# A change to a kernel

A Trainium2 kernel in raw Bass. Each change is traced through the code before it is run; then its result is given, and at the end why.

## The inputs

From the reference program:

~~~python
kernel_name = 'mk_metaformer_d1_conv_nchw384_r4_fc019b'
~~~

The reference program's inputs, by name, type and shape:

~~~text
x: float32 [1, 96, 48, 48]
L0_conv_w_qkv: float32 [288, 96]
L0_conv_b_qkv: float32 [288]
L0_conv_w_dw: float32 [288, 1, 3, 3]
L0_conv_b_dw: float32 [288]
L0_conv_w_proj: float32 [96, 96]
L0_conv_b_proj: float32 [96]
L0_conv_temperature: float32 [8, 1, 1]
L0_conv_a1: float32 [1]
L0_conv_a2: float32 [1]
L0_conv_a3: float32 [1]
L0_conv_a4: float32 [1]
L0_ffn_gate_w: float32 [96, 4]
L0_ffn_gate_b: float32 [4]
L0_ffn_w1: float32 [4, 96, 384]
L0_ffn_b1: float32 [4, 384]
L0_ffn_w2: float32 [4, 384, 96]
L0_ffn_b2: float32 [4, 96]
~~~

## The kernel

This version passes the check below. Parts that the changes do not touch are left out, as marked.

~~~python
import concourse.bass as bass
from concourse import mybir
from contextlib import ExitStack
F32 = mybir.dt.float32
F32R = mybir.dt.float32r
BF16 = mybir.dt.bfloat16
I32 = mybir.dt.int32
ALU = mybir.AluOpType
ACT = mybir.ActivationFunctionType
AX = mybir.AxisListType
C = 96
IMG = 48
TOK = IMG * IMG
POOL = IMG // 2
PIX = POOL * POOL
PAD = POOL + 2
HEADS = 8
DH = C // HEADS
KEEP = (DH // 2, DH * 2 // 3, DH * 3 // 4, DH * 4 // 5)
E = 4
HID = 4 * C
HT = HID // 128
NH = E * HT
CH = 384
NCH = TOK // CH
TPC = CH // 128
NT = TOK // 128
# ... lines 28 to 34 stand in the diff
HP = PIX // 2
P_QKV = 0
# ... lines 37 to 43 stand in the diff
P_B2 = P_A + 4
P_END = P_B2 + E
K_ID = 0
K_BLK = K_ID + 128
# ... lines 48 to 55 stand in the diff
        def sb(name, shape, dt=F32):
            return ctx.enter_context(nc.sbuf_tensor(name, shape, dt))
        def sem(name):
            return ctx.enter_context(nc.semaphore(name))
        psum = ctx.enter_context(nc.psum_tensor("psum", [128, 8 * BANK], F32))
        def bank(b, rows=C, cols=BANK, at=0):
            return psum[0:rows, b * BANK + at:b * BANK + at + cols]
        xs = sb("xs", [C, TOK])
        pars = sb("pars", [C + 1, P_END])
        cst = sb("cst", [128, K_END])
        ident = cst[:, K_ID:K_ID + 128]
        ident_b = sb("ident_b", [128, 128], BF16)
        sel_b = sb("sel_b", [128, E * C], BF16)
        sels = sb("sels", [3 * E, E * C])
        gate_r = sb("gate_r", [C + 1, 2 * E], F32R)
        w1s = sb("w1s", [C + 1, E * HID])
        w1_hi = sb("w1_hi", [C + 1, E * HID], F32R)
        w1_lo = sb("w1_lo", [C + 1, E * HID], F32R)
        w2s = sb("w2s", [128, NH * C])
        w2_hi = sb("w2_hi", [128, NH * C], F32R)
        w2_lo = sb("w2_lo", [128, NH * C], F32R)
        xT = sb("xT", [128, NT * C])
# ... lines 78 to 100 stand in the diff
        sc_blk = sb("sc_blk", [C, C])
        sc = sb("sc", [C, DH])
        nmax = sb("nmax", [C, 1])
        ex = sb("ex", [C, DH])
        above = sb("above", [C, DH * DH])
        equal = sb("equal", [C, DH * DH])
        rank = sb("rank", [C, DH])
# ... lines 108 to 113 stand in the diff
        go = sb("go", [C, PIX])
        pr = sb("pr", [C, PIX])
        g8 = sb("g8", [128, NT * 2 * E])
        vprod = sb("vprod", [C, 2 * PIX])
        gs = sb("gs", [128, NT * E])
        gm = sb("gm", [128, NT])
        ge = sb("ge", [128, NT * E])
# ... lines 121 to 123 left out
        gparts = sb("gparts", [128, NT * 3 * E], BF16)
        gateT = sb("gateT", [128, TOK], BF16)
        gb = sb("gb", [C, 2 * CH])
        hf = sb("hf", [128, 2 * 2 * CH])
        h_hi = sb("h_hi", [128, HB * 2 * CH], F32R)
        h_lo = sb("h_lo", [128, HB * 2 * CH], F32R)
        yg = sb("yg", [C, 2 * CH])
        x_in = sem("x_in")
        xt_in = [sem(f"xt_in{i}") for i in range(2)]
# ... lines 133 to 149 stand in the diff
        kconv_done, k_ready = sem("kconv_done"), sem("k_ready")
        qtap_done, qconv_done = sem("qtap_done"), sem("qconv_done")
        vprod_done, v_ready = sem("vprod_done"), sem("v_ready")
        ssq_done, rnorm_done = sem("ssq_done"), sem("rnorm_done")
        qkT_done, qkT_copied = sem("qkT_done"), sem("qkT_copied")
        rk_spread, score_done = sem("rk_spread"), sem("score_done")
# ... lines 156 to 163 stand in the diff
        l1_done, gelu_done, h_split, l2_done = sem("l1_done"), sem("gelu_done"), sem("h_split"), sem("l2_done")
        gb_done, gb_copied, y_gated, acc_done = sem("gb_done"), sem("gb_copied"), sem("y_gated"), sem("acc_done")
        out_done = sem("out_done")
        block = ctx.enter_context(nc.Block())
        def padded(g):
            return pooled[:, g * PAD * PAD:(g + 1) * PAD * PAD].rearrange("p (a b) -> p a b", b=PAD)
        def tap(g, t, r0=0, rows=POOL):
            dy, dx = divmod(t, 3)
# ... lines 172 to 177 stand in the diff
        def _(sp):
            hw = NT // 2 * C
            sp.dma_start(xT[:, 0:hw], xt[:, 0:hw]).then_inc(xt_in[0], 16)
            sp.dma_start(pars[:, :], par).then_inc(par_in, 16)
            sp.dma_start(w1s[0:C, :].rearrange("p (e h) -> p e h", e=E),
                         w1.rearrange("e d h -> d e h")).then_inc(w1_in, 16)
            sp.dma_start(w1s[C:C + 1, :], b1).then_inc(w1_in, 16)
            sp.dma_start(w2s[:, :].rearrange("p (j d) -> p j d", d=C),
                         w2.rearrange("e (t p) d -> p (e t) d", p=128)).then_inc(w2_in, 16)
            with sp.Fori(0, NCH) as c:
                sp.wait_ge(acc_done, c * E + E)
                sp.dma_start(out[:, bass.ds(c * CH, CH)], cols(xs, c)).then_inc(out_done, 16)
# ... lines 190 to 230 stand in the diff
                    if e:
                        pool.wait_ge(acc_done, c * E + e)
                    pool.tensor_tensor(cols(xs, c), cols(xs, c), cols(yg, e % 2), ALU.add).then_inc(acc_done, 1)
        @block.scalar
        def _(act):
            hw = NT // 2 * C
            act.dma_start(cst[:, :], const).then_inc(cst_in, 16)
            act.dma_start(xT[:, hw:], xt[:, hw:]).then_inc(xt_in[1], 16)
            act.dma_start(sels[:, :], sel).then_inc(sel_in, 16)
            act.dma_start(xs[:, :], x).then_inc(x_in, 16)
# ... lines 241 to 252 stand in the diff
                                   bias=pars[0:C, P_BDW + 2:P_BDW + 3]).then_inc(vprod_done, 1)
                else:
                    if t >= 3:
# ... lines 256 to 283 stand in the diff
                act.wait_ge(av_done, b + 1)
                act.activation(go[:, b * HP:(b + 1) * HP], bank(6 + b, cols=HP), ACT.Gelu).then_inc(gelu_o, 1)
            for b in range(2):
# ... lines 287 to 306 stand in the diff
                    if not (first and p < 2):
                        act.wait_ge(h_split, 2 * (c * NPAIR + p - 1))
                    act.activation(cols(hf, p % 2, 2 * CH).rearrange("p (j n) -> p j n", n=CH),
# ... lines 310 to 316 stand in the diff
                            act.activation(gateT[0:3 * E, b * 768:(b + 1) * 768],
# ... lines 318 to 324 stand in the diff
            with act.Fori(1, NCH) as c:
                chunk(c)
            for q in range(NPAIR - LAG, NPAIR):
                gates(NCH - 1, q)
        @block.vector
        def _(dve):
            chain = [0]
            def link(ins):
# ... lines 333 to 345 stand in the diff
                    z = slice(half * NT // 2, (half + 1) * NT // 2)
                    for k in tiles:
                        ready(k)
                        ins = dve.bn_stats(stats[:, k * 6:(k + 1) * 6], src(k))
                    link(ins)
                    for k in tiles:
                        ins = dve.bn_aggr(mv[:, 2 * k:2 * k + 2], stats[:, k * 6:(k + 1) * 6])
# ... lines 353 to 377 stand in the diff
                for b in range(2):
                    o = grid(qkc[:, b * HP:(b + 1) * HP])
                    i = tap(0, t, b * POOL // 2, POOL // 2)
                    if t == 0:
                        ins = dve.tensor_scalar(o, i, w, pars[0:C, P_BDW:P_BDW + 1], ALU.mult, ALU.add)
                    else:
                        dve.wait_ge(qtap_done, 2 * (t - 1) + b + 1)
                        ins = dve.scalar_tensor_tensor(o, i, w, o, ALU.mult, ALU.add)
# ... lines 386 to 392 stand in the diff
            link(dve.tensor_tensor(rk_blk[:, :], bank(1, cols=C), cst[0:C, K_BLK:K_BLK + C], ALU.mult))
            dve.wait_ge(score_done, 1)
            link(dve.scalar_tensor_tensor(sc_blk[:, :], bank(0, cols=C), rqt[:, 0:1], rk_blk[:, :], ALU.mult, ALU.mult))
            link(dve.tensor_reduce(sc[:, :], sc_blk[:, :].rearrange("p (h d) -> p d h", d=DH), AX.X, ALU.add))
            dve.tensor_reduce(nmax[:, :], sc[:, :], AX.X, ALU.max, negate=True).then_inc(nmax_done, 1)
# ... lines 398 to 404 left out
            link(dve.tensor_reduce(rank[:, :], sq3(above), AX.X, ALU.add))
            dve.wait_ge(exp_done, 1)
            for i, k in enumerate(KEEP):
                ins = dve.scalar_tensor_tensor(kept[:, i * DH:(i + 1) * DH], rank[:, :], float(k), ex[:, :],
                                               ALU.is_lt, ALU.mult, accum_out=ksum[:, i:i + 1])
# ... lines 410 to 419 stand in the diff
                              ALU.mult).then_inc(att_ready, 1)
# ... lines 421 to 447 stand in the diff
                link(dve.reciprocal(gm[:, :], gm[:, :]))
                link(dve.tensor_tensor(g3(gs), g3(ge), per_e(gm), ALU.mult))
                g4 = lambda t: t[:, :].rearrange("p (t i j) -> p t i j", i=E, j=E)
                gother = g3(gs).unsqueeze(2).broadcast_to([128, NT, E, E])
                gown = g3(gs).unsqueeze(3).broadcast_to([128, NT, E, E])
# ... lines 453 to 460 left out
                link(dve.tensor_scalar(gm[:, :], gm[:, :], 1e-9, None, ALU.add))
                link(dve.reciprocal(gm[:, :], gm[:, :]))
                link(dve.tensor_tensor(g3(gate), g3(gate), per_e(gm), ALU.mult))
                part = gparts[:, :].rearrange("p (t k e) -> p t k e", k=3, e=E)
                link(dve.tensor_copy(part[:, :, 0], g3(gate)))
# ... lines 466 to 481 stand in the diff
                    dve.wait_ge(gelu_done, n + 1)
                    if not (first and p < HB):
                        dve.wait_ge(l2_done, 2 * (n - HB + 1))
                    h = cols(hf, p % 2, 2 * CH)
                    hi, lo = cols(h_hi, p % HB, 2 * CH), cols(h_lo, p % HB, 2 * CH)
# ... lines 487 to 496 stand in the diff
            with dve.Fori(1, NCH) as c:
                chunk(c)
            for q in range(NPAIR - LAG, NPAIR):
# ... lines 500 to 534 stand in the diff
                    at = g * PIX + b * HP + t * C
                    ins = pe.transpose(bank(4 + 2 * g + b, cols=C, at=t * C), qkc[:, at:at + C], ident[0:C, 0:C])
                ins.then_inc(qkT_done, 1)
            pe.wait_ge(pool_done, 18)
# ... lines 539 to 555 stand in the diff
            pe.wait_ge(v_ready, 8)
            for b in range(2):
                pe.matmul(bank(6 + b, cols=HP), attT[:, :], vc[:, b * HP:(b + 1) * HP],
                          start=True, stop=True).then_inc(av_done, 1)
            for b in range(2):
# ... lines 561 to 634 stand in the diff
            for q in range(NPAIR - LAG, NPAIR):
                second_product(NCH - 1, q)
def _constants():
    import numpy as np
# ... lines 639 to 681 left out
~~~

## The check

Each version is built for the chip and then run in the instruction-level simulator with its race detector on. The run must end, and the outputs must be finite and agree with the reference within bounds. A version can fail by a data race, a semaphore race, a deadlock, NaN or inf, wrong values, a read of memory that it has not written, or a refusal by the build. The simulator fills memory that was never written with NaN and refuses most reads of bytes that still belong to an earlier tile.

## Change 1, to the kernel above

~~~diff
--- before.py
+++ after.py
@@ -28,7 +28,9 @@
 HALF = NCH // 2
 NPAIR = NH // 2
 LAG = 2
-GATE_STEP = 2
+IDLE = (0, 0, 0, 0, 0, 0, 0, 0)
+BY_SCALAR = (1, 4)
+QKV_BANKS = (0, 1, 2, 3, 6, 7)
 HB = 3
 BANK = 512
 TB = PIX // C
@@ -37,7 +39,8 @@
 P_PROJ = P_QKV + 3 * C
 P_GATE = P_PROJ + C
 P_DW = P_GATE + E
-P_BDW = P_DW + 27
+P_SPLIT = P_DW + 27
+P_BDW = P_SPLIT
 P_BPROJ = P_BDW + 3
 P_TEMP = P_BPROJ + 1
 P_A = P_TEMP + 1
@@ -48,8 +51,11 @@
 K_TRI = K_BLK + C
 K_TRIE = K_TRI + DH * DH
 K_END = K_TRIE + E * E
-def last_pair(e):
-    return (HT * e + HT - 1) // 2
+QKV_ORDER = [(g, c) for half in range(2) for g in (2, 1, 0) for c in range(half * HALF, (half + 1) * HALF)]
+def finished(q, first):
+    if first:
+        return {3: (0, 1), 4: (2,), 5: (3,)}.get(q, ())
+    return tuple(e for e in range(E) if (HT * e + HT - 1) // 2 == q)
 def build(nc, x, xt, par, b1, w1, w2, const, sel, out):
     ctx = ExitStack()
     with ctx:
@@ -78,23 +84,32 @@
         xnT = sb("xnT", [128, NT * C])
         stats = sb("stats", [128, NT * 6])
         mv = sb("mv", [128, NT * 2])
-        xn = sb("xn", [C + 1, TOK])
+        xn = sb("xn", [C, TOK])
         xn_hi = sb("xn_hi", [C + 1, TOK], F32R)
         xn_lo = sb("xn_lo", [C + 1, TOK], F32R)
         var = sb("var", [128, NT])
         seed = sb("seed", [128, NT])
         nhalf = sb("nhalf", [128, NT])
         newton = sb("newton", [128, NT])
+        newton2 = sb("newton2", [128, NT])
+        nmr = sb("nmr", [128, NT])
         pooled = sb("pooled", [C, 3 * PAD * PAD])
         qkc = sb("qkc", [C, 2 * PIX])
         qkT = sb("qkT", [C, 2 * PIX])
         vc = sb("vc", [C, PIX])
-        diag = sb("diag", [C, 9 * C])
+        par_hi = sb("par_hi", [C + 1, P_SPLIT], F32R)
+        par_lo = sb("par_lo", [C + 1, P_SPLIT], F32R)
+        diag_hi = sb("diag_hi", [C, 9 * C], F32R)
+        diag_lo = sb("diag_lo", [C, 9 * C], F32R)
+        kp_hi = sb("kp_hi", [C, PAD * PAD], F32R)
+        kp_lo = sb("kp_lo", [C, PAD * PAD], F32R)
+        idle_b = sb("idle_b", [128, BANK], BF16)
         sqj = sb("sqj", [C, PIX])
         ssq = sb("ssq", [C, 2])
         n2 = sb("n2", [C, 2])
         n2h = sb("n2h", [C, 2])
         n2t = sb("n2t", [C, 2])
+        n2u = sb("n2u", [C, 2])
         rnorm = sb("rnorm", [C, 2])
         rqt = sb("rqt", [C, 1])
         rk_blk = sb("rk_blk", [C, C])
@@ -108,6 +123,7 @@
         kept = sb("kept", [C, 4 * DH])
         ksum = sb("ksum", [C, 4])
         coef = sb("coef", [C, 4])
+        scaled = sb("scaled", [C, 4 * DH])
         att = sb("att", [C, DH])
         att_blk = sb("att_blk", [C, C])
         attT = sb("attT", [C, C])
@@ -133,17 +149,17 @@
         sel_in = sem("sel_in")
         par_in, cst_in, w1_in, w2_in = sem("par_in"), sem("cst_in"), sem("w1_in"), sem("w2_in")
         ones_set = sem("ones_set")
-        rows_set = sem("rows_set")
+        idle_set = sem("idle_set")
+        par_split = sem("par_split")
+        kp_split = sem("kp_split")
         lastrow_set = sem("lastrow_set")
         ident_set = sem("ident_set")
         diag_set = sem("diag_set")
         sel_set = sem("sel_set")
         w_split = sem("w_split")
         dve_chain = sem("dve_chain")
-        act_chain = sem("act_chain")
-        pool_chain = sem("pool_chain")
         ln = [{n: sem(f"ln{i}_{n}") for n in
-               ("stats", "normed", "turned", "xn")} for i in range(2)]
+               ("rstd", "by_vector", "by_scalar", "turned", "hi", "lo")} for i in range(2)]
         x2T_done = sem("x2T_done")
         gate_split = sem("gate_split")
         qkv_done, pool_done = sem("qkv_done"), sem("pool_done")
@@ -156,8 +172,7 @@
         nmax_done, exp_done = sem("nmax_done"), sem("exp_done")
         att_ready, attT_done, attT_copied = sem("att_ready"), sem("attT_done"), sem("attT_copied")
         av_done, gelu_o, proj_done, proj_ready = sem("av_done"), sem("gelu_o"), sem("proj_done"), sem("proj_ready")
-        x2_ready = sem("x2_ready")
-        split_hi, split_lo = sem("split_hi"), sem("split_lo")
+        x2_ready = [sem("x2_ready_vector"), sem("x2_ready_gpsimd")]
         gscore_done, gscore_copied, gsub_done, gexp_done, gparts_done = (
             sem("gscore_done"), sem("gscore_copied"), sem("gsub_done"), sem("gexp_done"), sem("gparts_done"))
         gT_done, gT_copied = sem("gT_done"), sem("gT_copied")
@@ -172,6 +187,15 @@
             return padded(g)[:, r0 + dy:r0 + dy + rows, dx:dx + POOL]
         def grid(ap):
             return ap.rearrange("p (a b) -> p a b", b=POOL)
+        def turn_bank(i, c):
+            return c % 2 if i == 1 and c < HALF else 4 + c % 2
+        def tap_of(t, ap, b):
+            dy, dx = divmod(t, 3)
+            r = b * POOL // 2 + dy
+            return ap[:, :].rearrange("p (a b) -> p a b", b=PAD)[:, r:r + POOL // 2, dx:dx + POOL]
+        def x2_views(b, y):
+            xv = xs[:, b * TOK // 2:(b + 1) * TOK // 2].rearrange("p (a y b x) -> p y a b x", y=2, b=POOL, x=2)
+            return xv[:, y], grid(pr[:, b * HP:(b + 1) * HP]).unsqueeze(3).broadcast_to([C, POOL // 2, POOL, 2])
         def cols(ap, c, n=CH):
             return ap[:, bass.ds(c * n, n)]
         @block.sync
@@ -190,41 +214,58 @@
             sp.wait_ge(out_done, 16 * NCH)
         @block.gpsimd
         def _(pool):
-            chain = [0]
-            def link(ins):
-                chain[0] += 1
-                ins.then_inc(pool_chain, 1)
-                pool.wait_ge(pool_chain, chain[0])
+            def low(dst, src, hi, done):
+                return pool.tensor_tensor(dst, src, hi.bitcast(F32), ALU.subtract).then_inc(done, 1)
             pool.memset(pooled[:, :], 0.0).then_inc(ones_set, 1)
-            pool.memset(gateT[:, :].bitcast(F32), 0.0).then_inc(ones_set, 1)
-            pool.wait_ge(par_in, 16)
-            pool.wait_ge(cst_in, 16)
-            for t in range(9):
-                pool.tensor_scalar(diag[:, t * C:(t + 1) * C], ident[0:C, 0:C],
-                                   pars[0:C, P_DW + 9 + t:P_DW + 10 + t], None, ALU.mult).then_inc(diag_set, 1)
-            pool.memset(sel_b[:, :].bitcast(F32), 0.0).then_inc(sel_set, 1)
-            pool.wait_ge(sel_set, 1)
-            pool.wait_ge(sel_in, 16)
-            pool.tensor_copy(sel_b[0:3 * E, :], sels[:, :]).then_inc(sel_set, 1)
-            pool.wait_ge(sel_set, 2)
-            pool.wait_ge(gate_split, 1)
-            pool.tensor_tensor(gate_r[:, E:2 * E], pars[:, P_GATE:P_GATE + E], gate_r[:, 0:E].bitcast(F32),
-                               ALU.subtract).then_inc(gate_split, 1)
-            pool.wait_ge(gate_split, 2)
+            pool.wait_ge(ones_set, 1)
             pool.memset(xn_hi[C:C + 1, :].bitcast(F32), 1.0).then_inc(lastrow_set, 1)
             pool.memset(xn_lo[C:C + 1, :].bitcast(F32), 0.0).then_inc(lastrow_set, 1)
             pool.wait_ge(lastrow_set, 2)
+            pool.wait_ge(par_in, 16)
+            pool.wait_ge(par_split, 1)
+            low(par_lo[:, :], pars[:, 0:P_SPLIT], par_hi[:, :], par_split)
+            pool.wait_ge(par_split, 2)
+            pool.wait_ge(cst_in, 16)
+            for c in range(NCH):
+                pool.wait_ge(ln[0]["hi"], c + 1)
+                low(cols(xn_lo, c)[0:C], cols(xn, c), cols(xn_hi, c)[0:C], ln[0]["lo"])
+                for t in range(3 * c, 3 * c + 3):
+                    src, dst = ((par_hi, diag_hi), (par_lo, diag_lo))[t // 9]
+                    w = P_DW + 9 + t % 9
+                    pool.tensor_scalar(dst[:, t % 9 * C:(t % 9 + 1) * C], ident[0:C, 0:C],
+                                       src[0:C, w:w + 1].bitcast(F32), None, ALU.mult).then_inc(diag_set, 1)
+            pool.wait_ge(kp_split, 1)
+            low(kp_lo[:, :], pooled[:, PAD * PAD:2 * PAD * PAD], kp_hi[:, :], kp_split)
             for t in range(1, 9):
                 pool.wait_ge(vprod_done, t + 1)
                 if t >= 2:
                     pool.wait_ge(v_ready, t - 1)
                 pool.tensor_tensor(vc[:, :], vc[:, :], vprod[:, (t % 2) * PIX:(t % 2 + 1) * PIX],
                                    ALU.add).then_inc(v_ready, 1)
-            pool.wait_ge(v_ready, 8)
             pool.wait_ge(w_split, 2)
-            pool.tensor_tensor(w1_lo[:, :], w1s[:, :], w1_hi[:, :].bitcast(F32), ALU.subtract).then_inc(w_split, 1)
-            pool.tensor_tensor(w2_lo[:, :], w2s[:, :], w2_hi[:, :].bitcast(F32), ALU.subtract).then_inc(w_split, 1)
+            low(w1_lo[:, :], w1s[:, :], w1_hi[:, :], w_split)
+            pool.wait_ge(w_split, 3)
+            low(w2_lo[:, :], w2s[:, :], w2_hi[:, :], w_split)
             pool.wait_ge(w_split, 4)
+            pool.wait_ge(gate_split, 1)
+            low(gate_r[:, E:2 * E], pars[:, P_GATE:P_GATE + E], gate_r[:, 0:E], gate_split)
+            pool.wait_ge(gate_split, 2)
+            pool.wait_ge(x_in, 16)
+            pool.wait_ge(proj_ready, 2)
+            for y in range(2):
+                xv, pv = x2_views(1, y)
+                pool.tensor_tensor(xv, xv, pv, ALU.add).then_inc(x2_ready[1], 1)
+            for c in range(NCH):
+                pool.wait_ge(ln[1]["hi"], c + 1)
+                low(cols(xn_lo, c)[0:C], cols(xn, c), cols(xn_hi, c)[0:C], ln[1]["lo"])
+            pool.wait_ge(ln[1]["lo"], NCH)
+            pool.memset(gateT[:, :].bitcast(F32), 0.0).then_inc(ones_set, 1)
+            pool.memset(sel_b[:, :].bitcast(F32), 0.0).then_inc(sel_set, 1)
+            pool.wait_ge(sel_set, 1)
+            pool.wait_ge(ones_set, 2)
+            pool.wait_ge(sel_in, 16)
+            pool.tensor_copy(sel_b[0:3 * E, :], sels[:, :]).then_inc(sel_set, 1)
+            pool.wait_ge(sel_set, 2)
             for c in range(NCH):
                 for e in range(E):
                     pool.wait_ge(y_gated, c * E + e + 1)
@@ -241,12 +282,26 @@
             act.wait_ge(cst_in, 16)
             act.activation(ident_b[:, :], ident, ACT.Copy).then_inc(ident_set, 1)
             act.wait_ge(par_in, 16)
+            act.activation(par_hi[:, :], pars[:, 0:P_SPLIT], ACT.Copy).then_inc(par_split, 1)
             act.activation(gate_r[:, 0:E], pars[:, P_GATE:P_GATE + E], ACT.Copy).then_inc(gate_split, 1)
-            for c in range(NCH):
-                act.wait_ge(ln[0]["turned"], c + 1)
-                act.activation(cols(xn, c)[0:C], bank(4 + c % 2, cols=CH), ACT.Copy).then_inc(ln[0]["xn"], 1)
-            act.wait_ge(pool_done, 6)
-            for t in range(9):
+            def normalise(i, c, src):
+                act.wait_ge(ln[i]["rstd"], c // HALF + 1)
+                for k in range(c * TPC, (c + 1) * TPC):
+                    act.activation(xnT[:, k * C:(k + 1) * C], src(k), ACT.Identity, scale=seed[:, k:k + 1],
+                                   bias=nmr[:, k:k + 1]).then_inc(ln[i]["by_scalar"], 1)
+            def take(i, c):
+                act.wait_ge(ln[i]["turned"], c + 1)
+                act.activation(cols(xn_hi, c)[0:C], bank(turn_bank(i, c), cols=CH), ACT.Copy)
+                act.activation(cols(xn, c), bank(turn_bank(i, c), cols=CH), ACT.Copy).then_inc(ln[i]["hi"], 1)
+            for half in range(2):
+                normalise(0, BY_SCALAR[half], lambda k: xT[:, k * C:(k + 1) * C])
+                for c in range(half * HALF, (half + 1) * HALF):
+                    take(0, c)
+            act.wait_ge(w1_in, 32)
+            act.activation(w1_hi[:, :], w1s[:, :], ACT.Copy).then_inc(w_split, 1)
+            act.wait_ge(w2_in, 16)
+            act.activation(w2_hi[:, :], w2s[:, :], ACT.Copy).then_inc(w_split, 1)
+            def v_product(t):
                 w = pars[0:C, P_DW + 18 + t:P_DW + 19 + t]
                 if t == 0:
                     act.activation(grid(vc[:, :]), tap(2, t), ACT.Identity, scale=w,
@@ -256,28 +311,29 @@
                         act.wait_ge(v_ready, t - 2)
                     act.activation(grid(vprod[:, (t % 2) * PIX:(t % 2 + 1) * PIX]), tap(2, t), ACT.Copy,
                                    scale=w).then_inc(vprod_done, 1)
-                if t == 2:
-                    act.wait_ge(w1_in, 32)
-                    act.activation(w1_hi[:, :], w1s[:, :], ACT.Copy).then_inc(w_split, 1)
-                if t == 4:
-                    act.wait_ge(w2_in, 16)
-                    act.activation(w2_hi[:, :], w2s[:, :], ACT.Copy).then_inc(w_split, 1)
+            act.wait_ge(pool_done, 12)
+            v_product(0)
+            v_product(1)
+            act.wait_ge(pool_done, 15)
+            act.activation(kp_hi[:, :], pooled[:, PAD * PAD:2 * PAD * PAD], ACT.Copy).then_inc(kp_split, 1)
+            for t in range(2, 7):
+                v_product(t)
             for b in range(2):
                 act.wait_ge(kconv_done, b + 1)
                 act.activation(qkc[:, PIX + b * HP:PIX + (b + 1) * HP], bank(2 + b, cols=HP), ACT.Identity,
                                bias=pars[0:C, P_BDW + 1:P_BDW + 2]).then_inc(k_ready, 1)
             act.wait_ge(k_ready, 2)
             act.activation(sqj[:, :], qkc[:, PIX:], ACT.Square, accum_out=ssq[:, 1:2]).then_inc(ssq_done, 1)
-            for b in range(2):
-                act.wait_ge(qkT_done, b + 1)
-                act.activation(qkT[:, PIX + b * HP:PIX + (b + 1) * HP], bank(6 + b, cols=HP),
-                               ACT.Copy).then_inc(qkT_copied, 1)
+            act.wait_ge(ssq_done, 1)
             act.wait_ge(qconv_done, 2)
-            act.wait_ge(ssq_done, 1)
             act.activation(sqj[:, :], qkc[:, 0:PIX], ACT.Square, accum_out=ssq[:, 0:1]).then_inc(ssq_done, 1)
-            for b in range(2):
-                act.wait_ge(qkT_done, b + 3)
-                act.activation(qkT[:, b * HP:(b + 1) * HP], bank(4 + b, cols=HP), ACT.Copy).then_inc(qkT_copied, 1)
+            for g in (1, 0):
+                for b in range(2):
+                    act.wait_ge(qkT_done, 2 * (1 - g) + b + 1)
+                    act.activation(qkT[:, g * PIX + b * HP:g * PIX + (b + 1) * HP],
+                                   bank(4 + 2 * g + b, cols=HP), ACT.Copy).then_inc(qkT_copied, 1)
+            v_product(7)
+            v_product(8)
             act.wait_ge(nmax_done, 1)
             act.activation(ex[:, :], sc[:, :], ACT.Exp, bias=nmax[:, 0:1]).then_inc(exp_done, 1)
             for b in range(2):
@@ -287,20 +343,17 @@
                 act.wait_ge(proj_done, b + 1)
                 act.activation(pr[:, b * HP:(b + 1) * HP], bank(b, cols=HP), ACT.Identity,
                                bias=pars[0:C, P_BPROJ:P_BPROJ + 1]).then_inc(proj_ready, 1)
-            for c in range(NCH):
-                act.wait_ge(ln[1]["turned"], c + 1)
-                act.activation(cols(xn_hi, c)[0:C], bank(c % 2, cols=CH), ACT.Copy).then_inc(split_hi, 1)
-            act.wait_ge(gscore_done, 1)
-            act.activation(g8[:, :], bank(4, 128, NT * 2 * E), ACT.Copy).then_inc(gscore_copied, 1)
-            act.wait_ge(gsub_done, 1)
-            act.activation(ge[:, :], gs[:, :], ACT.Exp).then_inc(gexp_done, 1)
-            def gates(c, q):
-                for e in range(E):
-                    if last_pair(e) == q:
-                        act.wait_ge(gb_done, c * E + e + 1)
-                        if not (isinstance(c, int) and c == 0 and e < 2):
-                            act.wait_ge(y_gated, c * E + e - 1)
-                        act.activation(cols(gb, e % 2), bank(6 + e % 2, cols=CH), ACT.Copy).then_inc(gb_copied, 1)
+            x2_tile = lambda k: bank(2 + k // TPC, 128, C, at=k % TPC * C)
+            normalise(1, BY_SCALAR[0], x2_tile)
+            for c in range(HALF):
+                take(1, c)
+            normalise(1, BY_SCALAR[1], x2_tile)
+            def gates(c, q, first=False):
+                for e in finished(q, first):
+                    act.wait_ge(gb_done, c * E + e + 1)
+                    if not (first and e < 2):
+                        act.wait_ge(y_gated, c * E + e - 1)
+                    act.activation(cols(gb, e % 2), bank(6 + e % 2, cols=CH), ACT.Copy).then_inc(gb_copied, 1)
             def chunk(c, first=False):
                 for p in range(NPAIR):
                     act.wait_ge(l1_done, c * NPAIR + p + 1)
@@ -310,7 +363,16 @@
                                    psum[:, (p % 2) * 2 * BANK:(p % 2 + 1) * 2 * BANK]
                                    .rearrange("p (j n) -> p j n", n=BANK)[:, :, 0:CH],
                                    ACT.Gelu).then_inc(gelu_done, 1)
-                    if first and p == GATE_STEP:
+                    if first and p == 0:
+                        for d in range(HALF, NCH):
+                            take(1, d)
+                    if first and p == 2:
+                        act.wait_ge(gscore_done, 1)
+                        act.activation(g8[:, :], bank(7, 128, NT * 2 * E), ACT.Copy).then_inc(gscore_copied, 1)
+                    if first and p == 3:
+                        act.wait_ge(gsub_done, 1)
+                        act.activation(ge[:, :], gs[:, :], ACT.Exp).then_inc(gexp_done, 1)
+                    if first and p == 4:
                         act.wait_ge(ones_set, 2)
                         for b in range(3):
                             act.wait_ge(gT_done, b + 1)
@@ -318,7 +380,7 @@
                                            psum[0:3 * E, (6 + b % 2) * BANK:(6 + b % 2) * BANK + 384].bitcast(BF16),
                                            ACT.Copy).then_inc(gT_copied, 1)
                     if p >= LAG:
-                        gates(c, p - LAG)
+                        gates(c, p - LAG, first)
                     elif not first:
                         gates(c - 1, p - LAG + NPAIR)
             chunk(0, True)
@@ -333,13 +395,18 @@
                 chain[0] += 1
                 ins.then_inc(dve_chain, 1)
                 dve.wait_ge(dve_chain, chain[0])
-            def rsqrt(y, v, nh, t):
+            def rsqrt(y, v, nh, t, u):
+                dve.tensor_scalar(nh, v, -0.5, None, ALU.mult)
                 link(dve.tensor_scalar(y.bitcast(I32), v.bitcast(I32), -0.5, 1597463007.0, ALU.mult, ALU.add))
-                link(dve.tensor_scalar(nh, v, -0.5, None, ALU.mult))
-                for _ in range(3):
-                    link(dve.tensor_tensor(t, y, y, ALU.mult))
-                    link(dve.tensor_tensor(t, t, nh, ALU.mult))
-                    link(dve.scalar_tensor_tensor(y, t, 1.5, y, ALU.add, ALU.mult))
+                link(dve.tensor_tensor(t, y, y, ALU.mult))
+                link(dve.tensor_tensor(t, t, nh, ALU.mult))
+                dve.scalar_tensor_tensor(y, t, 1.5, y, ALU.add, ALU.mult)
+                link(dve.scalar_tensor_tensor(u, t, 1.5, t, ALU.add, ALU.mult))
+                link(dve.scalar_tensor_tensor(t, t, 1.5, u, ALU.add, ALU.mult))
+                link(dve.scalar_tensor_tensor(y, t, 1.5, y, ALU.add, ALU.mult))
+                link(dve.tensor_tensor(t, y, y, ALU.mult))
+                link(dve.tensor_tensor(t, t, nh, ALU.mult))
+                return dve.scalar_tensor_tensor(y, t, 1.5, y, ALU.add, ALU.mult)
             def ln_vector(i, eps, src, ready):
                 for half in range(2):
                     tiles = range(half * NT // 2, (half + 1) * NT // 2)
@@ -353,25 +420,24 @@
                     link(ins)
                     link(dve.tensor_scalar(var[:, z], mv[:, :].rearrange("p (t k) -> p t k", k=2)[:, z, 1], eps,
                                            None, ALU.add))
-                    rsqrt(seed[:, z], var[:, z], nhalf[:, z], newton[:, z])
+                    link(rsqrt(seed[:, z], var[:, z], nhalf[:, z], newton[:, z], newton2[:, z]))
+                    dve.scalar_tensor_tensor(nmr[:, z], mv[:, :].rearrange("p (t k) -> p t k", k=2)[:, z, 0], -1.0,
+                                             seed[:, z], ALU.mult, ALU.mult).then_inc(ln[i]["rstd"], 1)
                     for k in tiles:
-                        dve.tensor_scalar(xnT[:, k * C:(k + 1) * C], src(k), mv[:, 2 * k:2 * k + 1],
-                                          seed[:, k:k + 1], ALU.subtract, ALU.mult).then_inc(ln[i]["normed"], 1)
+                        if k // TPC not in BY_SCALAR:
+                            dve.tensor_scalar(xnT[:, k * C:(k + 1) * C], src(k), mv[:, 2 * k:2 * k + 1],
+                                              seed[:, k:k + 1], ALU.subtract, ALU.mult).then_inc(ln[i]["by_vector"], 1)
             def x_arrives(k):
                 if k % (NT // 2) == 0:
                     dve.wait_ge(xt_in[k // (NT // 2)], 16)
-            dve.memset(xn[C:C + 1, :], 1.0).then_inc(rows_set, 1)
+            dve.memset(idle_b[:, :].bitcast(F32), 0.0).then_inc(idle_set, 1)
             ln_vector(0, 1e-6, lambda k: xT[:, k * C:(k + 1) * C], x_arrives)
-            n = 0
             dve.wait_ge(ones_set, 1)
-            for g in (2, 1, 0):
-                for c in range(NCH):
-                    dve.wait_ge(qkv_done, n + 1)
-                    src = bank((6, 7, 0, 1)[n % 4], cols=CH).rearrange(
-                        "p (a y b x) -> p a b y x", y=2, b=POOL, x=2)
-                    dve.tensor_reduce(padded(g)[:, 1 + 4 * c:5 + 4 * c, 1:1 + POOL], src, AX.XY,
-                                      ALU.max).then_inc(pool_done, 1)
-                    n += 1
+            for n, (g, c) in enumerate(QKV_ORDER):
+                dve.wait_ge(qkv_done, n + 1)
+                src = bank(QKV_BANKS[n % 6], cols=CH).rearrange("p (a y b x) -> p a b y x", y=2, b=POOL, x=2)
+                dve.tensor_reduce(padded(g)[:, 1 + 4 * c:5 + 4 * c, 1:1 + POOL], src, AX.XY,
+                                  ALU.max).then_inc(pool_done, 1)
             dve.wait_ge(pool_done, 18)
             for t in range(9):
                 w = pars[0:C, P_DW + t:P_DW + t + 1]
@@ -386,7 +452,7 @@
                     ins.then_inc(qtap_done if t < 8 else qconv_done, 1)
             dve.wait_ge(ssq_done, 2)
             link(dve.tensor_scalar(n2[:, :], ssq[:, :], 1e-24, None, ALU.max))
-            rsqrt(rnorm[:, :], n2[:, :], n2h[:, :], n2t[:, :])
+            link(rsqrt(rnorm[:, :], n2[:, :], n2h[:, :], n2t[:, :], n2u[:, :]))
             dve.tensor_tensor(rqt[:, :], rnorm[:, 0:1], pars[0:C, P_TEMP:P_TEMP + 1], ALU.mult).then_inc(rnorm_done, 1)
             dve.wait_ge(rnorm_done, 1)
             dve.wait_ge(rk_spread, 1)
@@ -410,10 +476,10 @@
             link(ins)
             link(dve.reciprocal(coef[:, :], ksum[:, :]))
             link(dve.tensor_tensor(coef[:, :], coef[:, :], pars[0:C, P_A:P_A + 4], ALU.mult))
-            link(dve.tensor_scalar(att[:, :], kept[:, 0:DH], coef[:, 0:1], None, ALU.mult))
-            for i in range(1, 4):
-                link(dve.scalar_tensor_tensor(att[:, :], kept[:, i * DH:(i + 1) * DH], coef[:, i:i + 1], att[:, :],
-                                              ALU.mult, ALU.add))
+            by_k = lambda t: t[:, :].rearrange("p (k d) -> p k d", d=DH)
+            link(dve.tensor_tensor(by_k(scaled), by_k(kept), coef[:, :].unsqueeze(2).broadcast_to([C, 4, DH]),
+                                   ALU.mult))
+            link(dve.tensor_reduce(att[:, :], scaled[:, :].rearrange("p (k d) -> p d k", d=DH), AX.X, ALU.add))
             dve.tensor_tensor(att_blk[:, :].rearrange("p (h d) -> p h d", d=DH),
                               att[:, :].unsqueeze(1).broadcast_to([C, HEADS, DH]),
                               cst[0:C, K_BLK:K_BLK + C].rearrange("p (h d) -> p h d", d=DH),
@@ -421,27 +487,22 @@
             dve.wait_ge(attT_done, 1)
             dve.tensor_copy(attT[:, :], bank(4, cols=C)).then_inc(attT_copied, 1)
             dve.wait_ge(x_in, 16)
-            for b in range(2):
-                dve.wait_ge(proj_ready, b + 1)
-                xv = xs[:, b * TOK // 2:(b + 1) * TOK // 2].rearrange("p (a y b x) -> p y a b x", y=2, b=POOL, x=2)
-                pv = grid(pr[:, b * HP:(b + 1) * HP]).unsqueeze(3).broadcast_to([C, POOL // 2, POOL, 2])
-                for y in range(2):
-                    dve.tensor_tensor(xv[:, y], xv[:, y], pv, ALU.add).then_inc(x2_ready, 1)
+            dve.wait_ge(proj_ready, 1)
+            for y in range(2):
+                xv, pv = x2_views(0, y)
+                dve.tensor_tensor(xv, xv, pv, ALU.add).then_inc(x2_ready[0], 1)
             def x2_arrives(k):
                 if k % TPC == 0:
                     dve.wait_ge(x2T_done, k // TPC + 1)
             ln_vector(1, 1e-5, lambda k: bank(2 + k // TPC, 128, C, at=k % TPC * C), x2_arrives)
-            for c in range(NCH):
-                dve.wait_ge(split_hi, c + 1)
-                dve.tensor_tensor(cols(xn_lo, c)[0:C], bank(c % 2, cols=CH), cols(xn_hi, c)[0:C].bitcast(F32),
-                                  ALU.subtract).then_inc(split_lo, 1)
             g3 = lambda t: t[:, :].rearrange("p (t e) -> p t e", e=E)
             per_e = lambda t: t[:, :].unsqueeze(2).broadcast_to([128, NT, E])
             g8v = g8[:, :].rearrange("p (t k e) -> p t k e", k=2, e=E)
-            dve.wait_ge(gscore_copied, 1)
-            link(dve.tensor_tensor(g3(gs), g8v[:, :, 0], g8v[:, :, 1], ALU.add))
-            link(dve.tensor_reduce(gm[:, :], g3(gs), AX.X, ALU.max))
-            dve.tensor_tensor(g3(gs), g3(gs), per_e(gm), ALU.subtract).then_inc(gsub_done, 1)
+            def score_steps():
+                dve.wait_ge(gscore_copied, 1)
+                link(dve.tensor_tensor(g3(gs), g8v[:, :, 0], g8v[:, :, 1], ALU.add))
+                link(dve.tensor_reduce(gm[:, :], g3(gs), AX.X, ALU.max))
+                dve.tensor_tensor(g3(gs), g3(gs), per_e(gm), ALU.subtract).then_inc(gsub_done, 1)
             def gate_steps():
                 dve.wait_ge(gexp_done, 1)
                 link(dve.tensor_reduce(gm[:, :], g3(ge), AX.X, ALU.add))
@@ -466,16 +527,15 @@
                 link(dve.tensor_tensor(g3(gs), g3(gate), part[:, :, 0], ALU.subtract))
                 link(dve.tensor_copy(part[:, :, 1], g3(gs)))
                 dve.tensor_tensor(part[:, :, 2], g3(gs), part[:, :, 1], ALU.subtract).then_inc(gparts_done, 1)
-            def outputs(c, q):
-                for e in range(E):
-                    if last_pair(e) == q:
-                        dve.wait_ge(l2_done, c * NH + (e + 1) * HT)
-                        dve.wait_ge(gb_copied, c * E + e + 1)
-                        if not (isinstance(c, int) and c == 0 and e < 2):
-                            dve.wait_ge(acc_done, c * E + e - 1)
-                        dve.scalar_tensor_tensor(cols(yg, e % 2), bank(4 + e % 2, cols=CH),
-                                                 pars[0:C, P_B2 + e:P_B2 + e + 1], cols(gb, e % 2),
-                                                 ALU.add, ALU.mult).then_inc(y_gated, 1)
+            def outputs(c, q, first=False):
+                for e in finished(q, first):
+                    dve.wait_ge(l2_done, c * NH + (e + 1) * HT)
+                    dve.wait_ge(gb_copied, c * E + e + 1)
+                    if not (first and e < 2):
+                        dve.wait_ge(acc_done, c * E + e - 1)
+                    dve.scalar_tensor_tensor(cols(yg, e % 2), bank(4 + e % 2, cols=CH),
+                                             pars[0:C, P_B2 + e:P_B2 + e + 1], cols(gb, e % 2),
+                                             ALU.add, ALU.mult).then_inc(y_gated, 1)
             def chunk(c, first=False):
                 for p in range(NPAIR):
                     n = c * NPAIR + p
@@ -487,10 +547,12 @@
                     dve.tensor_copy(hi, h).then_inc(h_split, 1)
                     dve.wait_ge(h_split, 2 * n + 1)
                     dve.tensor_tensor(lo, h, hi.bitcast(F32), ALU.subtract).then_inc(h_split, 1)
-                    if first and p == 1:
+                    if first and p == 2:
+                        score_steps()
+                    if first and p == 3:
                         gate_steps()
                     if p >= LAG:
-                        outputs(c, p - LAG)
+                        outputs(c, p - LAG, first)
                     elif not first:
                         outputs(c - 1, p - LAG + NPAIR)
             chunk(0, True)
@@ -500,35 +562,56 @@
                 outputs(NCH - 1, q)
         @block.tensor
         def _(pe):
-            def turn_back(i, banks, read):
-                for c in range(NCH):
-                    if c >= 2:
-                        pe.wait_ge(read, c - 1)
-                    for t in range(TPC):
-                        k = c * TPC + t
-                        pe.wait_ge(ln[i]["normed"], k + 1)
-                        ins = pe.transpose(bank(banks[c % 2], cols=128, at=t * 128), xnT[:, k * C:(k + 1) * C], ident)
-                    ins.then_inc(ln[i]["turned"], 1)
+            def idle(n, b):
+                for _ in range(n):
+                    pe.matmul(bank(b, 128), idle_b[:, 0:128], idle_b[:, :], start=True, stop=True)
+            def turn_back(i, c):
+                if c >= 2:
+                    pe.wait_ge(ln[i]["hi"], c - 1)
+                which = "by_scalar" if c in BY_SCALAR else "by_vector"
+                before = sum((d in BY_SCALAR) == (c in BY_SCALAR) for d in range(c)) * TPC
+                if i == 1 and c == HALF:
+                    pe.wait_ge(ln[i][which], before + TPC)
+                for t in range(TPC):
+                    k = c * TPC + t
+                    pe.wait_ge(ln[i][which], before + t + 1)
+                    ins = pe.transpose(bank(turn_bank(i, c), cols=128, at=t * 128), xnT[:, k * C:(k + 1) * C], ident)
+                ins.then_inc(ln[i]["turned"], 1)
+            def three(o, w_hi, w_lo, m_hi, m_lo, start=True, stop=True):
+                pe.matmul(o, w_hi, m_hi, start=start, stop=False)
+                pe.matmul(o, w_lo, m_hi, start=False, stop=False)
+                return pe.matmul(o, w_hi, m_lo, start=False, stop=stop)
+            pe.wait_ge(idle_set, 1)
+            idle(IDLE[0], 3)
             pe.wait_ge(cst_in, 16)
-            turn_back(0, (4, 5), ln[0]["xn"])
-            pe.wait_ge(par_in, 16)
-            pe.wait_ge(rows_set, 1)
-            n = 0
-            for g in (2, 1, 0):
-                for c in range(NCH):
-                    if n < NCH:
-                        pe.wait_ge(ln[0]["xn"], c + 1)
-                    if n >= 4:
-                        pe.wait_ge(pool_done, n - 3)
-                    pe.matmul(bank((6, 7, 0, 1)[n % 4], cols=CH), pars[:, P_QKV + g * C:P_QKV + (g + 1) * C],
-                              cols(xn, c), start=True, stop=True).then_inc(qkv_done, 1)
-                    n += 1
-            pe.wait_ge(pool_done, 12)
-            pe.wait_ge(diag_set, 9)
+            for n, (g, c) in enumerate(QKV_ORDER):
+                if n % 9 == 0:
+                    for d in range(c, c + HALF):
+                        turn_back(0, d)
+                        if n == 0:
+                            idle(IDLE[1], 3)
+                    pe.wait_ge(par_split, 2)
+                    pe.wait_ge(lastrow_set, 2)
+                if g == 2:
+                    pe.wait_ge(ln[0]["lo"], c + 1)
+                if n >= 6:
+                    pe.wait_ge(pool_done, n - 5)
+                w = slice(P_QKV + g * C, P_QKV + (g + 1) * C)
+                three(bank(QKV_BANKS[n % 6], cols=CH), par_hi[:, w], par_lo[:, w], cols(xn_hi, c),
+                      cols(xn_lo, c)).then_inc(qkv_done, 1)
+            pe.wait_ge(pool_done, 16)
+            pe.wait_ge(diag_set, 18)
+            pe.wait_ge(kp_split, 1)
             for b in range(2):
                 for t in range(9):
-                    ins = pe.matmul(bank(2 + b, cols=HP), diag[:, t * C:(t + 1) * C],
-                                    tap(1, t, b * POOL // 2, POOL // 2), start=(t == 0), stop=(t == 8))
+                    d = slice(t * C, (t + 1) * C)
+                    pe.matmul(bank(2 + b, cols=HP), diag_hi[:, d], tap_of(t, kp_hi, b), start=(t == 0), stop=False)
+                    pe.matmul(bank(2 + b, cols=HP), diag_lo[:, d], tap_of(t, kp_hi, b), start=False, stop=False)
+            pe.wait_ge(kp_split, 2)
+            for b in range(2):
+                for t in range(9):
+                    ins = pe.matmul(bank(2 + b, cols=HP), diag_hi[:, t * C:(t + 1) * C], tap_of(t, kp_lo, b),
+                                    start=False, stop=(t == 8))
                 ins.then_inc(kconv_done, 1)
             def turn(g, b):
                 for t in range(TB // 2):
@@ -539,17 +622,21 @@
             for b in range(2):
                 pe.wait_ge(k_ready, b + 1)
                 turn(1, b)
+            idle(IDLE[2], 1)
             for b in range(2):
                 pe.wait_ge(qconv_done, b + 1)
                 turn(0, b)
+            idle(IDLE[3], 1)
             pe.wait_ge(qkT_copied, 4)
             for j in range(TB):
                 ins = pe.matmul(bank(0, cols=C), qkT[:, j * C:(j + 1) * C], qkT[:, PIX + j * C:PIX + (j + 1) * C],
                                 start=(j == 0), stop=(j == TB - 1))
             ins.then_inc(score_done, 1)
+            idle(IDLE[7], 5)
             pe.wait_ge(rnorm_done, 1)
             pe.matmul(bank(1, cols=C), rnorm[:, 1:2].broadcast_to([C, C]), ident[0:C, 0:C],
                       start=True, stop=True).then_inc(rk_spread, 1)
+            idle(IDLE[4], 5)
             pe.wait_ge(att_ready, 1)
             pe.transpose(bank(4, cols=C), att_blk[:, :], ident[0:C, 0:C]).then_inc(attT_done, 1)
             pe.wait_ge(attT_copied, 1)
@@ -561,74 +648,81 @@
                 pe.wait_ge(gelu_o, b + 1)
                 pe.matmul(bank(b, cols=HP), pars[0:C, P_PROJ:P_PROJ + C], go[:, b * HP:(b + 1) * HP],
                           start=True, stop=True).then_inc(proj_done, 1)
+            idle(IDLE[5], 2)
             for c in range(NCH):
-                pe.wait_ge(x2_ready, 2 * (c // HALF + 1))
+                pe.wait_ge(x2_ready[c // HALF], 2)
                 for t in range(TPC):
                     k = c * TPC + t
                     ins = pe.transpose(bank(2 + c, 128, C, at=t * C), xs[:, k * 128:(k + 1) * 128], ident[0:C, 0:C])
                 ins.then_inc(x2T_done, 1)
-            turn_back(1, (0, 1), split_lo)
-            pe.wait_ge(split_lo, NCH)
-            pe.wait_ge(lastrow_set, 2)
-            pe.wait_ge(gate_split, 2)
-            for k in range(NT):
-                w = slice(k * 128, (k + 1) * 128)
-                pe.matmul(bank(4, 128, 2 * E, at=k * 2 * E), xn_hi[:, w], gate_r[:, :], start=True, stop=False,
-                          skip_group_check=True)
-                ins = pe.matmul(bank(4, 128, E, at=k * 2 * E), xn_lo[:, w], gate_r[:, 0:E], start=False, stop=True,
-                                skip_group_check=True)
-            ins.then_inc(gscore_done, 1)
+            idle(IDLE[6], 0)
+            for c in range(HALF):
+                turn_back(1, c)
+            def gate_scores():
+                pe.wait_ge(ln[1]["lo"], NCH)
+                pe.wait_ge(gate_split, 2)
+                for k in range(NT):
+                    w = slice(k * 128, (k + 1) * 128)
+                    pe.matmul(bank(7, 128, 2 * E, at=k * 2 * E), xn_hi[:, w], gate_r[:, :], start=True, stop=False,
+                              skip_group_check=True)
+                    ins = pe.matmul(bank(7, 128, E, at=k * 2 * E), xn_lo[:, w], gate_r[:, 0:E], start=False,
+                                    stop=True, skip_group_check=True)
+                ins.then_inc(gscore_done, 1)
+            def turn_gates():
+                pe.wait_ge(gparts_done, 1)
+                for b in range(3):
+                    if b == 2:
+                        pe.wait_ge(gT_copied, 1)
+                    dst = psum[0:3 * E, (6 + b % 2) * BANK:(6 + b % 2) * BANK + 384].bitcast(BF16)
+                    for t in range(6):
+                        k = b * 6 + t
+                        ins = pe.transpose(dst[:, t * 128:(t + 1) * 128],
+                                           gparts[:, k * 3 * E:(k + 1) * 3 * E], ident_b[:, :])
+                    ins.then_inc(gT_done, 1)
+            pe.wait_ge(ln[1]["hi"], HALF)
+            pe.wait_ge(ln[1]["lo"], 1)
             pe.wait_ge(w_split, 4)
             def first_product(c, p):
                 for j in (2 * p, 2 * p + 1):
-                    o = bank(2 * (p % 2) + j % 2, 128, CH)
                     w = slice(j * 128, (j + 1) * 128)
-                    pe.matmul(o, w1_hi[:, w], cols(xn_hi, c), start=True, stop=False)
-                    pe.matmul(o, w1_hi[:, w], cols(xn_lo, c), start=False, stop=False)
-                    ins = pe.matmul(o, w1_lo[:, w], cols(xn_hi, c), start=False, stop=True)
+                    ins = three(bank(2 * (p % 2) + j % 2, 128, CH), w1_hi[:, w], w1_lo[:, w], cols(xn_hi, c),
+                                cols(xn_lo, c))
                 ins.then_inc(l1_done, 1)
-            def second_product(c, q):
-                for e in range(E):
-                    if last_pair(e) == q:
-                        if not (isinstance(c, int) and c == 0 and e < 2):
-                            pe.wait_ge(gb_copied, c * E + e - 1)
-                        pe.matmul(bank(6 + e % 2, cols=CH), sel_b[:, e * C:(e + 1) * C], cols(gateT, c),
-                                  start=True, stop=True).then_inc(gb_done, 1)
+            def second_product(c, q, first=False):
+                for e in finished(q, first):
+                    if not (first and e < 2):
+                        pe.wait_ge(gb_copied, c * E + e - 1)
+                    pe.matmul(bank(6 + e % 2, cols=CH), sel_b[:, e * C:(e + 1) * C], cols(gateT, c),
+                              start=True, stop=True).then_inc(gb_done, 1)
                 pe.wait_ge(h_split, 2 * (c * NPAIR + q + 1))
                 for j in (2 * q, 2 * q + 1):
                     e, t = divmod(j, HT)
-                    if t == 0 and not (isinstance(c, int) and c == 0 and e < 2):
+                    if t == 0 and not (first and e < 2):
                         pe.wait_ge(y_gated, c * E + e - 1)
                     o = bank(4 + e % 2, cols=CH)
                     w = slice(j * C, (j + 1) * C)
                     at = (q % HB) * 2 * CH + (j % 2) * CH
-                    pe.matmul(o, w2_hi[:, w], h_hi[:, at:at + CH], start=(t == 0), stop=False)
-                    pe.matmul(o, w2_hi[:, w], h_lo[:, at:at + CH], start=False, stop=False)
-                    ins = pe.matmul(o, w2_lo[:, w], h_hi[:, at:at + CH], start=False, stop=(t == HT - 1))
+                    ins = three(o, w2_hi[:, w], w2_lo[:, w], h_hi[:, at:at + CH], h_lo[:, at:at + CH],
+                                start=(t == 0), stop=(t == HT - 1))
                     ins.then_inc(l2_done, 1)
             def chunk(c, first=False):
                 for p in range(NPAIR):
                     if not (first and p < 2):
                         pe.wait_ge(gelu_done, c * NPAIR + p - 1)
                     first_product(c, p)
+                    if first and p == 1:
+                        for d in range(HALF, NCH):
+                            turn_back(1, d)
+                        pe.wait_ge(ln[1]["hi"], NCH)
                     if p >= LAG:
-                        second_product(c, p - LAG)
+                        second_product(c, p - LAG, first)
                     elif not first:
                         second_product(c - 1, p - LAG + NPAIR)
-                    if first and p == GATE_STEP:
-                        pe.wait_ge(gparts_done, 1)
-                        for b in range(3):
-                            if b == 2:
-                                pe.wait_ge(gT_copied, 1)
-                            dst = psum[0:3 * E, (6 + b % 2) * BANK:(6 + b % 2) * BANK + 384].bitcast(BF16)
-                            for t in range(6):
-                                k = b * 6 + t
-                                ins = pe.transpose(dst[:, t * 128:(t + 1) * 128],
-                                                   gparts[:, k * 3 * E:(k + 1) * 3 * E], ident_b[:, :])
-                            ins.then_inc(gT_done, 1)
+                    if first and p == 2:
+                        gate_scores()
+                    if first and p == 4:
+                        turn_gates()
                         pe.wait_ge(gT_copied, 3)
-            pe.wait_ge(sel_set, 2)
-            pe.wait_ge(gsub_done, 1)
             chunk(0, True)
             with pe.Fori(1, NCH) as c:
                 chunk(c)
~~~

### Trace

1. The diff in order.
   - Constants: `IDLE` is all zeros, and `BY_SCALAR`, `QKV_BANKS`, `QKV_ORDER` and `finished` are new.
   - Tensors: new split copies `par_hi/lo`, `diag_hi/lo`, `kp_hi/lo`; small `nmr`, `newton2`, `n2u`, `scaled`; `xn` loses its last row.
   - Semaphores: `par_split`, `kp_split`, `idle_set`, the new `ln` keys, and a list for `x2_ready`.
   - GpSimd: takes the low halves and half of the residual. The `gateT` and `sel_b` set-up moves to after the second norm.
   - Scalar: normalises chunks 1 and 4, writes `xn_hi` and `xn`, and runs its gate work at pairs 2, 3, 4.
   - Vector: a shorter `rsqrt`, `nmr`, and score steps at pair 2.
   - Tensor: three-term products, a new bank order, gate work inside chunk 0, and the waits in front of `chunk(0, True)` go.

2. `rsqrt`. With t = nh·y², `dve.scalar_tensor_tensor(y, t, 1.5, y, ...)` is unlinked, while u = (t+1.5)t and then t = (t+1.5)u are linked. That gives t(t+1.5)², which is nh times the new y squared. Is the unlinked y seen later? Two linked instructions follow on the same queue before y is read, so the values hold. `nmr` is -mean·seed, matching `scale=seed, bias=nmr`.

3. Transposes of the norms. In `turn_back`, `before` for chunks 0..5 is 0, 0, 3, 6, 3, 9, with scalar chunks 1 and 4. Vector increments come for tiles 0-2, 6-8, 9-11, 15-17, so chunk 5 waits for 10, 11, 12. These agree.

4. Do the second norm's turn banks overwrite x2 tiles? x2 chunk c lies in bank 2+c. Turns 0..2 use banks 0, 1, 0; turns 3..5 use 5, 4, 5. Bank 5 holds x2 chunk 3, and `if i == 1 and c == HALF` waits for by_vector 9, that chunk's last tile. Bank 4 (chunk 2) was read earlier on the same Vector queue. Reuse of banks waits for "hi" ≥ c-1, which follows both Scalar reads. Closed.

5. QKV banks. n=6 reuses bank 0 after `pool_done` ≥ 1; n=17 waits for 12, the reader of n=11. The key convolution writes banks 2 and 3, last used by n=14 and n=15, and waits for `pool_done` 16. Keys are complete at n=14, so `pool_done` 15 suits `kp_hi`; values at n=11 suit 12. `diag_set` reaches 18 over six groups of three. Closed.

6. Chunk 0, is there a cycle? NPAIR is 6.
   - Tensor runs products 0 and 1, then turns 3..5. Turn 5 needs "hi" 4, which Scalar gives after gelu 0.
   - At p=2 `gate_scores` waits for "lo" 6 from GpSimd. Scalar copies `g8` at p=2, and Vector subtracts.
   - At p=3 Scalar runs the exponential and Vector makes `gparts`.
   - At p=4 Tensor turns the gates, Scalar copies them, and Tensor waits for `gT_copied` 3.
   - At p=5 `finished(3, True)` is (0, 1). Vector needs `l2_done` 6, produced by p=4, then makes `y_gated` 2, so Tensor's `y_gated` ≥ 1 for e=2 is met. No cycle.

7. Gate banks. Scores go to bank 7, x2 chunk 5, whose Vector readers turn 5 waited for. `turn_gates` uses 6 and 7: bank 6 was read by Scalar for chunk 4 (waited for in turn 4), and bank 7 by the `g8` copy, ahead of `gparts_done`. Closed. Second products start in bank 4 after `pe.wait_ge(ln[1]["hi"], NCH)`, so that bank is free.

8. Readers of the moved buffers. `gateT`: GpSimd runs `pool.memset(gateT...).then_inc(ones_set, 1)`, Scalar runs `act.wait_ge(ones_set, 2)` before its three copies, and Tensor waits for `gT_copied` 3. Closed.

9. `sel_b`: which wait orders its writes before Tensor's read? The writers are `pool.memset(sel_b[:, :].bitcast(F32), 0.0).then_inc(sel_set, 1)` and `pool.tensor_copy(sel_b[0:3 * E, :], sels[:, :]).then_inc(sel_set, 1)`. The reader is `pe.matmul(bank(6 + e % 2, cols=CH), sel_b[:, e * C:(e + 1) * C], cols(gateT, c), ...)`, first at p=5, e=0. The removed `pe.wait_ge(sel_set, 2)` was the only Tensor wait on that semaphore. The Tensor block is printed in full, and none replaces it; `pool.wait_ge(sel_set, 2)` only holds GpSimd.

10. Does another chain cover it?
    - `ones_set` 2 comes from the `gateT` memset, issued ahead of both `sel_b` writes. The copy itself waits for `ones_set` 2, so it comes after that signal.
    - `ln[1]["lo"]` 6 and `w_split` 4 are both earlier on GpSimd.
    - `gT_copied` carries Scalar's knowledge of `ones_set` 2 and `gparts_done`; neither includes `sel_set`.
    - `acc_done` follows `sel_set` 2, but the first such increment depends on `y_gated`, which depends on this matmul.
    - The `sel_in` DMA is waited for by GpSimd alone.

    So nothing orders the copy into `sel_b` before the first two reads. The Trainium skill's overview says engines run in parallel and synchronise only through semaphores. In time the copy likely lands first, giving correct numbers, yet the pair remains unordered.

11. Other removals. `gsub_done` before chunk 0 is covered by bank 7's chain through `gparts_done`. `pool.wait_ge(v_ready, 8)` served later GpSimd work that does not touch `vc`. `x2_ready` list waits of 2 each match two increments from one engine. The two halves of `xs` and `pr` are disjoint, and GpSimd waits for `x_in` and `proj_ready` 2. `ident_b` is written early on Scalar, before the gelu signals Tensor waits for. These close.

12. Operands: GpSimd touches only SBUF in the new lines. PSUM reads sit on Scalar and Vector, and `low` reads bitcast F32 halves. `par_lo` and `xn_lo` last rows are written before `lastrow_set` 2 and `par_split` 2, which Tensor awaits. No refusal appears.

13. Forecast: the only fault found is the unordered write and read of `sel_b` between GpSimd and Tensor. It exists on every schedule as a missing order, so the race detector should report a data race. If the detector only saw actual timing, the run would probably end with right values.

Verdict before the run: it fails with a data race (chance of passing: 10 in 100).

### Result

The version failed with a data race.

~~~text
RaceCondition: Single-core race (core 0)
READ(sel_b) without proper synchronization with prior op WRITE(sel_b) which is Pool instruction #55, but this READ is only synchronized with Pool instructions through #54.
Prior Instruction I-170 :  PL Memset out=[dt.float32@sel_b_set:[[192, 128], [1, 192]]] mode=Const constant=0  update:S[sel_set]++1
Current Instruction I-1432 :  PE Matmult out=[dt.float32@psum_set+3072:[[4096, 96], [1, 384]]] in=[dt.bfloat16@gateT_set:[[2304, 128], [1, 384]], dt.bfloat16@sel_b_set:[[384, 128], [1, 96]]] start_tensor_calc=True stop_tensor_calc=True tile_size=(128, 128) tile_position=(0, 0)  update:S[gb_done]++1
~~~

## Trying a fix

Steps 9 and 10 found it. Pool #55 is the `sel_b` memset, and I-1432 is the Tensor `gb_done` matmul reading `sel_b`, ordered only through #54, likely the `gateT` memset. Tensor needs `sel_set` 2, covering memset and copy; after the gate turns it delays chunk 0 least.

~~~diff
--- before.py
+++ after.py
@@ -724,4 +724,5 @@
                         turn_gates()
                         pe.wait_ge(gT_copied, 3)
+                        pe.wait_ge(sel_set, 2)
             chunk(0, True)
             with pe.Fori(1, NCH) as c:
~~~

The wait counts both `sel_b` writes and precedes the first gate product at p=5; later products follow on Tensor's queue. No cycle arises: GpSimd reaches the copy after `ln[1]["lo"]` 6, `ones_set` 2 and `sel_in`, none of which needs Tensor work after p=4. Both increments are counted, so no semaphore race follows. The remaining risk is a second fault in the later gate, accumulation or loop code, which the first report may have hidden. Chance of passing: 90 in 100.

The patched version passed the check.

The run confirms that `pe.wait_ge(sel_set, 2)` orders both writes ahead of the first gate matmul and builds no deadlock; the patched version was not run on a chip. It cures the fault. "Delays chunk 0 least" is unsupported: no time was measured, and at the end of p=4 the wait also stands ahead of product 5, which does not read `sel_b`. It could stand directly before p=5's second product.

## Why change 1 failed

Before the change the deleted `pe.wait_ge(sel_set, 2)` in front of `chunk(0, True)` ordered the `sel_b` memset and copy ahead of the gate matmuls. So did Tensor's waits for `lastrow_set` 2, `gate_split` 2 and `w_split` 4, which GpSimd then signalled after its own `pool.wait_ge(sel_set, 2)`. The change moved the set-up behind those signals and also deleted the wait; the fault needs both. The Trainium skill's architecture page gives the rule that decides the case: engines run in parallel, only semaphores order them, and unsynchronised access to the same memory is a real hazard. A chip could therefore read `sel_b` too early and compute wrong gates. How often was not measured.

The trace in hindsight. The forecast was right. Step 9 decided it, by pairing the removed wait with the `sel_b` matmul, and step 10 excluded the other chains. Step 10 holds for the "first two reads", and the missing order reaches further: all four gate matmuls of chunk 0, e=0 to 3 (the last two issued in the loop's first pass), precede the first Tensor wait that carries `acc_done`, namely `y_gated` 3 in chunk 1. The step stresses the copy, while the message names the memset; both lack the order. Its remark that the copy "likely lands first" is a guess the result does not test.

To carry over. When a buffer's set-up is moved later on one engine, or a wait is deleted on the reader's engine, find for every write a chain of semaphores, through other engines if need be, that starts at or after that write's completion and ends in a wait of the reader before its first read. A signal from the instruction just ahead of the write does not cover it.
